# A change to a kernel

A Trainium2 kernel in raw Bass. Each change is traced through the code before it is run; then its result is given, and at the end why.

## The inputs

From the reference program:

~~~python
kernel_name = 'mk_gnn_resnorm_d4_gnn_r32_080f7c'
~~~

The reference program's inputs, by name, type and shape:

~~~text
x: float32 [50000, 160]
src: int32 [50000]
dst: int32 [50000]
edge_attr_16: float32 [50000, 16]
edge_attr_3: float32 [50000, 3]
edge_attr_4: float32 [50000, 4]
edge_attr_64: float32 [50000, 64]
edge_attr_8: float32 [50000, 8]
node_vec1: float32 [50000, 1]
L0_gnn_ln1_w0: float32 [64]
L0_gnn_ln1_b0: float32 [64]
L0_gnn_ln1_w1: float32 [32]
L0_gnn_ln2_w0: float32 [64]
L0_gnn_ln2_b0: float32 [64]
L0_gnn_ln2_w1: float32 [32]
L0_gnn_msrc_ws: float32 [64, 64]
L0_gnn_msrc_wv: float32 [32, 32]
L0_gnn_mdst_ws: float32 [64, 64]
L0_gnn_mdst_bs: float32 [64]
L0_gnn_mdst_wv: float32 [32, 32]
L0_gnn_rw1: float32 [64, 64]
L0_gnn_rb1: float32 [64]
L0_gnn_rg1: float32 [64]
L0_gnn_rbe1: float32 [64]
L0_gnn_rw2: float32 [64, 64]
L0_gnn_rb2: float32 [64]
L0_gnn_rg2: float32 [64]
L0_gnn_rbe2: float32 [64]
L0_gnn_rw3: float32 [64, 224]
L0_gnn_roff: float32 [224]
L0_gnn_lin_ws: float32 [96, 128]
L0_gnn_lin_bs: float32 [128]
L0_gnn_lin_wv: float32 [128, 32]
L0_gnn_alpha_dot: float32 [8, 8]
L0_gnn_proj_ws: float32 [64, 64]
L0_gnn_proj_bs: float32 [64]
L0_gnn_proj_wv: float32 [32, 32]
L0_gnn_f1_ws: float32 [64, 192]
L0_gnn_f1_bs: float32 [192]
L0_gnn_f1_wv: float32 [32, 64]
L0_gnn_f2_ws: float32 [128, 64]
L0_gnn_f2_bs: float32 [64]
L0_gnn_f2_wv: float32 [64, 32]
L1_gnn_Wfc1: float32 [16, 64]
L1_gnn_Wfc2: float32 [64, 192]
L1_gnn_Wsc0: float32 [64, 64]
L1_gnn_Wsc1: float32 [32, 32]
L1_gnn_Wl1_0: float32 [64, 64]
L1_gnn_Wl1_1: float32 [32, 32]
L1_gnn_Wl2_s: float32 [96, 64]
L1_gnn_Wl2_v: float32 [96, 32]
L1_gnn_Wa: float32 [96, 1]
L2_gnn_sc_w0: float32 [64, 64]
L2_gnn_sc_w1: float32 [32, 32]
L2_gnn_lin1_w0: float32 [64, 64]
L2_gnn_lin1_w1: float32 [32, 32]
L2_gnn_fc_w1: float32 [8, 64]
L2_gnn_fc_w2: float32 [64, 192]
L2_gnn_lin2_w0: float32 [96, 64]
L2_gnn_lin2_w1: float32 [96, 32]
L2_gnn_lin3_w: float32 [96, 1]
L3_gnn_lin1_ws: float32 [64, 64]
L3_gnn_lin1_wv: float32 [32, 32]
L3_gnn_fc_w1: float32 [64, 64]
L3_gnn_fc_w2: float32 [64, 224]
L3_gnn_sc_ws: float32 [64, 96]
L3_gnn_sc_wv: float32 [32, 32]
L3_gnn_lin2_ws: float32 [96, 96]
L3_gnn_lin2_wv: float32 [128, 32]
~~~

## The kernel

This version passes the check below. Parts that the changes do not touch are left out, as marked.

~~~python
from contextlib import ExitStack
import numpy as np
import concourse.bass as bass
from concourse import mybir
F32 = mybir.dt.float32
I32 = mybir.dt.int32
ALU = mybir.AluOpType
ACT = mybir.ActivationFunctionType
AX_X = mybir.AxisListType.X
P = 128
CHUNK = 512
TILES = CHUNK // P
C0, C1 = 64, 32
D = C0 + 3 * C1
XS = 4 * C0
XD = 4 * D
# ... lines 17 to 22 left out
SUM_COLS = (SUMS, EROW, EROW, AGG)
# ... lines 24 to 70 left out
    def __init__(self, sem, unit=1, credit=2):
        self.sem, self.unit, self.count, self.credit = sem, unit, credit, credit
    def after(self, n):
        return (n + self.count) * self.unit
# ... lines 75 to 78 left out
        self.g, self.slot, self.quad, self.half, self.quarter = g, k % 2, k % 4, half, quarter
def pipeline(eng, chunks, stages):
    most = max(d for _, d in stages)
    lead = most + (-most) % 4
    rounds = (chunks - lead) // 4
    def static(t):
        for stage, d in stages:
            if 0 <= t - d < chunks:
                stage(Step(t - d, t - d, (t - d) // 2, (t - d) // 4))
    for t in range(lead):
        static(t)
    with eng.Fori(0, rounds) as i:
        for k in range(4):
            for stage, d in stages:
                c = lead + k - d
                stage(Step(i * 4 + c, c, i * 2 + c // 2, i + c // 4))
    for t in range(lead + 4 * rounds, chunks + most):
        static(t)
def ahead(g, k, chunks):
    return min(g + k, chunks) if type(g) is int else g + k
def gnn_kernel(nc, inp, out):
    chunks = inp["x"].shape[0]
# ... lines 101 to 103 left out
    def sb(name, shape, dt=F32, own=None):
        return (own or ctx).enter_context(nc.sbuf_tensor(name, shape, dt))
    def two(name, shape, dt=F32, own=None):
        return [sb(f"{name}_{k}", shape, dt, own) for k in range(2)]
# ... lines 108 to 118 left out
    with ctx:
        src_table, dst_table = dram("src_table", [nodes, D]), dram("dst_table", [nodes, D])
# ... lines 121 to 129 left out
        def W(name, rows=None, cols=None):
            r, c = SHAPES[name]
            r0, r1 = rows or (0, r)
# ... lines 133 to 138 left out
        idx = two("edge_idx", [P, 2 * TILES], I32)
# ... lines 140 to 147 left out
        work, y = two("work", [P, TILES, D]), two("y", [P, TILES, D])
# ... lines 149 to 164 left out
        ready = signal("ready", 1, 1)
        attr_in = slots("attr_in", 16)
        idx_in = slots("idx_in", 16)
        edge_in = slots("edge_in", 48)
        rows_in, rows_b_in = slots("rows_in", 64, 0), slots("rows_b_in", 64, 0)
# ... lines 170 to 184 left out
        mid_step, pre_step, sum_step = signal("mid_step"), signal("pre_step"), signal("sum_step")
# ... lines 186 to 209 left out
            def did(self, _):
                self.n += 1
                return self.n
            def after(self, n):
                return self.sig.after(self.first + n)
# ... lines 215 to 218 left out
        def precompute(eng, *values):
            for v in values:
                if type(v) is not int:
                    eng.compute_val(v)
# ... lines 223 to 232 left out
        def segment_matrix(dve, slot, chain):
            return chain.did(dve.tensor_tensor(
                seg[slot][:], dst_row[slot][:],
                spread(idx[slot][:, TILES:], 2, [P, TILES, P]), ALU.is_equal).then_inc(chain.sem, 1))
        def messages(dve, chain, es, ev, w, attr6, to, with_scalar, crossed):
# ... lines 238 to 246 left out
            outer = chain.did(dve.tensor_tensor(view(0, C0), w[:, :, 64:128], es, ALU.mult).then_inc(chain.sem, 1))
            dot = chain.did(dve.tensor_tensor(view3(1), ev[:, :, 0:3], spread(e1[:, :, 0:3], 3, four), ALU.mult).then_inc(chain.sem, 1))
            if with_scalar:
                s0 = chain.did(dve.tensor_tensor(view(2, C0), es, e0.broadcast_to([P, TILES, C0]), ALU.mult).then_inc(chain.sem, 1))
# ... lines 251 to 253 left out
            if with_scalar:
                dve.wait_ge(chain.sem, chain.after(s0))
                chain.did(dve.tensor_tensor(m[:, :, 0:C0], w[:, :, 0:64], view(2, C0), ALU.mult).then_inc(chain.sem, 1))
                dve.wait_ge(chain.sem, chain.after(v0))
                v3 = chain.did(dve.tensor_tensor(vec_to, part(128, 160), view3(3), ALU.mult).then_inc(chain.sem, 1))
            else:
                chain.did(dve.tensor_tensor(m[:, :, 0:C0], w[:, :, 0:64], es, ALU.mult).then_inc(chain.sem, 1))
# ... lines 261 to 264 left out
            chain.did(dve.tensor_tensor(
                outer_to, spread(view(0, C0), 2, [P, TILES, 3, C0]),
                spread(e1[:, :, 0:3], 3, [P, TILES, 3, C0]), ALU.mult).then_inc(chain.sem, 1))
            dve.wait_ge(chain.sem, chain.after(dot))
            last = chain.did(dve.tensor_tensor(m[:, :, 64:96], w[:, :, 160:192], view3(1)[:, :, 0], ALU.mult).then_inc(chain.sem, 1))
# ... lines 270 to 281 left out
        def mix(pe, to, of, w_s, w_v, cols=P):
# ... lines 283 to 289 left out
        def edge_layer(layer):
            fan, radial_scale, w_cols, parts, v_at = LAYERS[layer]
            crossed = layer == 3
            table, scalars = e_rows[layer], inp[f"scal_e{layer}"]
            steps = 10 + 4 * crossed
            SEG = (4, 5, 0, 4)
            with ExitStack() as own, nc.Block() as block:
# ... lines 297 to 301 left out
                def _(sp):
                    def load_edges(s):
# ... lines 304 to 306 left out
                        sp.dma_start(idx[s.slot][:], inp["edge_idx"][bass.ds(s.g, 1)].rearrange("o p t -> (o p) t")) \
                            .then_inc(idx_in[s.slot].sem, 16)
# ... lines 309 to 311 left out
                        sp.wait_ge(mid_step.sem, mid_step.after((s.g - 1) * steps))
# ... lines 313 to 322 left out
                def _(pool):
                    def gather(s):
                        precompute(pool, idx_in[s.slot].after(s.half + 1), mid_step.after((s.g - 3) * steps))
                        pool.wait_ge(ready.sem, 1)
                        pool.wait_ge(idx_in[s.slot].sem, idx_in[s.slot].after(s.half + 1))
                        pool.wait_ge(mid_step.sem, mid_step.after((s.g - 3) * steps))
                        for t in range(TILES):
# ... lines 330 to 332 left out
                            ).then_inc(rows_in[s.slot].sem, 16)
                    pipeline(pool, chunks, [(gather, 0)])
                @block.tensor
                def _(pe):
# ... lines 337 to 343 left out
                    def weights(s):
                        pe.wait_ge(hid_sb.sem, hid_sb.after(s.g + 1))
                        pe.wait_ge(w_sb.sem, w_sb.after(s.g))
                        for k in range(2):
                            last = pe.matmul(psum[:, 2 + k, 0:2 * w_cols], hid_p[:, k * P:(k + 1) * P],
                                             W(f"fc2_{layer}"), start=True, stop=True)
                        last.then_inc(w_mm.sem, 1)
                    def sums(s):
                        pe.wait_ge(mid_step.sem, mid_step.after((s.g + 1) * steps))
# ... lines 353 to 379 left out
                def _(act):
# ... lines 381 to 385 left out
                    def weights(s):
                        if crossed:
                            act.wait_ge(rows_in[s.slot].sem, rows_in[s.slot].after(s.half + 1))
                            act.activation(erow[s.quad][:, :, EROW:EROW + 64], erow[s.quad][:, :, 1 + C0:1 + C0 + 64],
                                           ACT.Copy).then_inc(wrap_sb.sem, 1)
                        act.wait_ge(w_mm.sem, w_mm.after(s.g + 1))
                        act.wait_ge(mid_step.sem, mid_step.after((s.g - 1) * steps))
                        act.activation(radial[s.slot][:, :, 0:w_cols].rearrange("p (b t) c -> p b t c", b=2),
                                       psum[:, 2:4, 0:2 * w_cols].rearrange("p b (t c) -> p b t c", t=2), ACT.Copy) \
                            .then_inc(w_sb.sem, 1)
# ... lines 396 to 407 left out
                def _(dve):
                    def prepare(s):
# ... lines 410 to 412 left out
                        dve.wait_ge(idx_in[s.slot].sem, idx_in[s.slot].after(s.half + 1))
                        dve.wait_ge(agg_mm.sem, agg_mm.after(parts * (s.g - 1)))
                        segment_matrix(dve, s.slot, chain)
                        dve.wait_ge(rows_in[s.slot].sem, rows_in[s.slot].after(s.half + 1))
                        chain.did(dve.tensor_tensor(
                            attr[s.slot][:], attr[s.slot][:],
                            erow[s.quad][:, :, 0:1].broadcast_to([P, TILES, 6]), ALU.mult).then_inc(chain.sem, 1))
                        chain.end()
                    def message(s):
# ... lines 422 to 449 left out
        def join(layer):
            cols, table = SUM_COLS[layer], seg_rows[layer]
# ... lines 452 to 483 left out
        def load_nodes(sp, s, table, done, steps, pre_steps, turned=None):
            precompute(sp, done.after((s.g - 3) * steps), pre_step.after((s.g - 1) * pre_steps))
            sp.wait_ge(ready.sem, 1)
            sp.wait_ge(done.sem, done.after((s.g - 3) * steps))
# ... lines 488 to 490 left out
            sp.dma_start(idx[s.slot][:, 0:TILES], row_of_dram[bass.ds(s.g * CHUNK, CHUNK), :]
                         .rearrange("(p t) o -> p (t o)", t=TILES)).then_inc(idx_in[s.slot].sem, 16)
            sp.dma_start(xin[s.quad][:], table[bass.ds(s.g, 1)].rearrange("o p c -> (o p) c")) \
                .then_inc(node_in[s.slot].sem, 16)
        def gather_sums(pool, s, layer, done, steps):
            precompute(pool, idx_in[s.slot].after(s.half + 1), done.after((s.g - 3) * steps))
            pool.wait_ge(ready.sem, 1)
            pool.wait_ge(idx_in[s.slot].sem, idx_in[s.slot].after(s.half + 1))
            pool.wait_ge(done.sem, done.after((s.g - 3) * steps))
            for t in range(TILES):
# ... lines 501 to 503 left out
                ).then_inc(rows_in[s.slot].sem, 16)
        def store_nodes(sp, s, table):
# ... lines 506 to 508 left out
            sp.dma_start(table[bass.ds(s.g, 1)].rearrange("o p c -> (o p) c"), xo[s.quad][:]) \
                .then_inc(node_out[s.quad].sem, 16)
# ... lines 511 to 526 left out
        def final_sums(dve, s, chain, tail):
# ... lines 528 to 531 left out
            if tail is not None:
                dve.wait_ge(node_out[s.quad].sem, node_out[s.quad].after(s.quarter))
                dve.wait_ge(ets_sb.sem, ets_sb.after(s.g - 3))
                chain.did(dve.tensor_copy(xo[s.quad][:, XD:], tail).then_inc(chain.sem, 1))
        def root(pool, s, at, n, done, steps, sig, later=0):
            precompute(pool, done.after((s.g + 1) * steps - later))
            pool.wait_ge(ready.sem, 1)
            pool.wait_ge(done.sem, done.after((s.g + 1) * steps - later))
# ... lines 540 to 558 left out
        def turn_out(pe, s, to):
# ... lines 560 to 563 left out
            turn(pe, to, xo[s.quad]).then_inc(xt3_mm.sem, 1)
# ... lines 565 to 581 left out
        def node_layer(layer):
            table = x_rows[layer]
# ... lines 584 to 592 left out
            with nc.Block() as block:
                @block.sync
                def _(sp):
                    def store_out(s):
# ... lines 597 to 599 left out
                        sp.dma_start(out[bass.ds(s.g * CHUNK, CHUNK), :].rearrange("(p t) c -> p t c", t=TILES),
                                     work[s.slot][:]).then_inc(out_out[s.slot].sem, 16)
# ... lines 602 to 613 left out
                def _(pe):
                    def front(s):
# ... lines 616 to 619 left out
                        turn(pe, TURN, xin[s.quad]).then_inc(xt_mm.sem, 1)
# ... lines 621 to 629 left out
                    pipeline(pe, chunks, stages)
                @block.scalar
                def _(act):
# ... lines 633 to 636 left out
                    def gates(s):
                        st = stats[s.quad]
# ... lines 639 to 648 left out
                    def norm_out(s):
                        st = stats[s.quad]
                        act.wait_ge(bias_sb.sem, bias_sb.after(s.g + 1))
                        act.wait_ge(out_out[s.slot].sem, out_out[s.slot].after(s.half))
                        for t in range(TILES):
                            last = act.activation(work[s.slot][:, t, :], yq[s.quad][:, t, :], ACT.Identity,
# ... lines 655 to 662 left out
                    pipeline(act, chunks, stages)
                @block.gpsimd
                def _(pool):
                    pipeline(pool, chunks, [
                        (lambda s: gather_sums(pool, s, layer, sum_step, sum_steps), 0),
                        (lambda s: root(pool, s, 32, TILES, sum_step, sum_steps, root2_sb), 2)])
                @block.vector
                def _(dve):
                    def before(s):
                        chain = Chain(pre_step, s.g, pre_steps)
                        dve.wait_ge(chain.sem, chain.after(0))
                        st, sums, attrs = stats[s.quad], agg[s.quad], xin[s.quad][:, XD:XD + TILES]
                        dve.wait_ge(node_in[s.slot].sem, node_in[s.slot].after(s.half + 1))
                        dve.wait_ge(rows_in[s.slot].sem, rows_in[s.slot].after(s.half + 1))
                        dve.wait_ge(sum_step.sem, sum_step.after((s.g - 1) * sum_steps))
                        if layer == 1:
                            chain.did(dve.tensor_tensor(st[:, coef:coef + 4], sums[:, :, 0], xin[s.quad][:, XD + TILES:],
# ... lines 680 to 716 left out
                    def combine(s):
                        chain = Chain(sum_step, s.g, sum_steps)
                        dve.wait_ge(chain.sem, chain.after(0))
                        st, x, sums = stats[s.quad], xin[s.quad], agg[s.quad]
                        attrs, yy = x[:, XD:XD + TILES], yq[s.quad]
                        dve.wait_ge(pre_step.sem, pre_step.after((s.g + 1) * pre_steps))
                        dve.wait_ge(norm_sb.sem, norm_sb.after(s.g - 3))
                        if layer < 3:
# ... lines 725 to 734 left out
                            for t in range(TILES):
                                k = k1[:, t:t + 1]
                                chain.did(dve.scalar_tensor_tensor(
                                    yy[:, t, 0:C0], by_tile(flat[:, sc_s(s):sc_v(s)])[:, t, :], k, by_tile(x[:, 0:XS])[:, t, :],
                                    ALU.mult, ALU.add).then_inc(chain.sem, 1))
                                one.append(chain.did(dve.scalar_tensor_tensor(
                                    yy[:, t, C0:].rearrange("p (i c) -> p i c", i=3),
                                    by_part(flat[:, sc_v(s):sc_v(s) + 3 * P])[:, :, t, :], k, by_part(x[:, XS:XD])[:, :, t, :],
                                    ALU.mult, ALU.add).then_inc(chain.sem, 1)))
                            for t in range(TILES):
                                dve.wait_ge(chain.sem, chain.after(one[t]))
                                k = chain.did(dve.scalar_tensor_tensor(
                                    yy[:, t, :], sums[:, t, 1:D + 1], k2[:, t:t + 1], yy[:, t, :], ALU.mult, ALU.add).then_inc(chain.sem, 1))
                        else:
# ... lines 749 to 751 left out
                            chain.did(dve.tensor_tensor(yy[:, :, 0:C0], g[:, :, 0:64], by_tile(x[:, 0:XS]), ALU.add).then_inc(chain.sem, 1))
                            dve.wait_ge(chain.sem, chain.after(k))
                            zv = z[:, :, 96:].rearrange("p t (i c) -> p i t c", i=3)
                            k = chain.did(dve.tensor_tensor(zv, zv, spread(g[:, :, 64:96], 1, [P, 3, TILES, C1]),
                                                            ALU.mult).then_inc(chain.sem, 1))
                            dve.wait_ge(chain.sem, chain.after(k))
                            k = chain.did(dve.tensor_tensor(yy[:, :, C0:].rearrange("p t (c i) -> p i t c", i=3), zv,
# ... lines 759 to 762 left out
                    pipeline(dve, chunks, [(combine, 1), (lambda s: final_bias(dve, s), 2), (before, 0)])
# ... lines 764 to 767 left out
            for sig in (*node_in, *idx_in, *rows_in):
# ... lines 769 to 778 left out
        def node_pre():
            pre_steps, scale_steps = 2 * TILES + 4, 2 * TILES + 2
            with ExitStack() as own, nc.Block() as block:
                tables = two("tables", [P, 2, TILES, D], own=own)
                where = two("where", [P, 2 * TILES], I32, own=own)
                normed, squares = two("normed", [P, XD], own=own), two("squares", [P, XD - XS], own=own)
                @block.sync
                def _(sp):
                    def load(s):
# ... lines 788 to 791 left out
                        sp.dma_start(xin[s.quad][:], x_rows[0][bass.ds(s.g, 1)].rearrange("o p c -> (o p) c")) \
                            .then_inc(pre_in[s.slot].sem, 16)
                    def store(s):
# ... lines 795 to 797 left out
                        for k, table in enumerate((src_table, dst_table)):
                            sp.dma_start(table[bass.ds(s.g * CHUNK, CHUNK), :].rearrange("(p t) c -> p t c", t=TILES),
                                         tables[s.slot][:, k]).then_inc(table_out[s.slot].sem, 16)
                    def load_place(s):
# ... lines 802 to 804 left out
                        sp.dma_start(where[s.slot][:], place_dram[bass.ds(s.g, 1)].rearrange("o p t -> (o p) t")) \
                            .then_inc(place_in[s.slot].sem, 16)
                    pipeline(sp, chunks, [(load, 0), (load_place, 1), (store, 3)])
# ... lines 808 to 810 left out
                def _(dve):
                    def statistics(s):
                        chain = Chain(pre_step, s.g, pre_steps)
                        dve.wait_ge(chain.sem, chain.after(0))
                        st, x = stats[s.quad], xin[s.quad]
# ... lines 816 to 828 left out
                    def scale(s):
                        chain = Chain(scale_step, s.g, scale_steps)
                        dve.wait_ge(chain.sem, chain.after(0))
                        st, x, n = stats[s.quad], xin[s.quad], normed[s.slot]
# ... lines 833 to 847 left out
                    pipeline(dve, chunks, [(statistics, 0), (scale, 1)])
                @block.gpsimd
                def _(pool):
                    def place(s):
# ... lines 852 to 854 left out
                        for t in range(0, 2):
                            pool.indirect_dma_start(
                                row_of_dram, bass.IndirectOffsetOnAxis(where[s.slot][:, t:t + 1], 0),
                                where[s.slot][:, TILES + t:TILES + t + 1], None, bounds_check=nodes - 1, oob_is_err=False,
                            ).then_inc(placed[s.slot].sem, 16)
                    pipeline(pool, chunks, [
                        (lambda s: root(pool, s, 32, 2 * TILES, pre_step, pre_steps, root_sb), 0), (place, 1)])
# ... lines 862 to 864 left out
                def _(pe):
# ... lines 866 to 882 left out
                    pipeline(pe, chunks, [(front, 0), (back, 0)])
                @block.scalar
                def _(act):
# ... lines 886 to 889 left out
                    def back(s):
# ... lines 891 to 893 left out
                        act.activation(tables[s.slot][:, :, :, 0:C0],
                                       psum[:, b, :].rearrange("p (k t c) -> p k t c", k=2, t=TILES), ACT.Copy)
                        v = flat[:, (b + 1) * 512:(b + 1) * 512 + 768].rearrange("p (i k t c) -> p k i t c", i=3, k=2, t=TILES)
                        for k in range(2):
                            last = act.activation(tables[s.slot][:, k, :, C0:].rearrange("p t (i c) -> p i t c", i=3),
                                                  v[:, k], ACT.Copy)
                        last.then_inc(table_sb.sem, 1)
                    pipeline(act, chunks, [(front, 0), (back, 0)])
            for sig in (xt_mm, xt_sb, sc_mm, table_sb, root_sb):
                sig.passed(chunks)
            for sig in (*pre_in, *table_out, *place_in, *placed):
                sig.passed(chunks // 2)
# ... lines 906 to 919 stand in the diff
                pen, lg = two("pen", [HEADS, CHUNK], own=own), two("lg", [HEADS, CHUNK], own=own)
                VAR, SECOND = 2 * P, 2 * P
                @block.sync
                def _(sp):
                    def load_scalars(s):
# ... lines 925 to 927 left out
                        sp.dma_start(scal_e[s.slot][:], inp["scal_e3"][bass.ds(s.g, 1)].rearrange("o f e -> (o f) e")) \
                            .then_inc(hid_in[s.slot].sem, 16)
                    def load_vectors(s):
                        precompute(sp, mid_step.after((s.g - 3) * steps), var2_step.after((s.g - 1) * 4))
                        sp.wait_ge(ready.sem, 1)
                        sp.wait_ge(mid_step.sem, mid_step.after((s.g - 3) * steps))
                        sp.wait_ge(var2_step.sem, var2_step.after((s.g - 1) * 4))
# ... lines 935 to 943 stand in the diff
                        precompute(sp, fmax_sb.after(s.g - 1))
                        sp.wait_ge(ready.sem, 1)
                        sp.wait_ge(fmax_sb.sem, fmax_sb.after(s.g - 1))
                        sp.dma_start(pen[s.slot][:], pen_dram[0, bass.ds(s.g * CHUNK, CHUNK)].partition_broadcast(HEADS)) \
                            .then_inc(pre_in[s.slot].sem, 16)
                    def store_values(s):
# ... lines 950 to 952 left out
                        sp.dma_start(values_dram[bass.ds(s.g * CHUNK, CHUNK), :].rearrange("(t p) c -> p t c", p=P),
                                     gate_v[s.slot][:]).then_inc(values_out[s.slot].sem, 16)
                    def store_tops(s):
                        precompute(sp, fmax_sb.after(s.g + 1), logit_sb.after(s.g + 1))
                        sp.wait_ge(ready.sem, 1)
                        sp.wait_ge(fmax_sb.sem, fmax_sb.after(s.g + 1))
                        sp.wait_ge(logit_sb.sem, logit_sb.after(s.g + 1))
# ... lines 960 to 983 stand in the diff
                    def root_first(s):
                        if type(s.g) is int and s.g < 2:
# ... lines 986 to 989 left out
                    def root(s):
                        both = type(s.g) is not int or s.g + 2 < chunks
                        precompute(pool, var1_step.after(ahead(s.g, 3, chunks)), var2_step.after((s.g + 1) * 4))
                        pool.wait_ge(ready.sem, 1)
# ... lines 994 to 1000 stand in the diff
                        for k in range(2):
                            last = pe.transpose(psum[:, 6, to + k * P:to + (k + 1) * P], of[:, k * P:(k + 1) * P], ident)
                        last.then_inc(sig.sem, 1)
                    def r1(s):
# ... lines 1005 to 1010 left out
                    def r2(s):
# ... lines 1012 to 1017 left out
                    def h1(s):
# ... lines 1019 to 1024 left out
                    def h2(s):
# ... lines 1026 to 1039 left out
                    def messages_t(s):
                        pe.wait_ge(mid_step.sem, mid_step.after((s.g + 1) * steps))
# ... lines 1042 to 1048 left out
                    def weights(s, r):
                        if r == 0:
                            pe.wait_ge(silu2_sb.sem, silu2_sb.after(s.g + 1))
                        pe.wait_ge(w_sb.sem, w_sb.after(2 * s.g + r))
                        pe.matmul(psum[:, 7, 0:448], u_2[:, r * P:(r + 1) * P], W("w3"), start=True, stop=True) \
                            .then_inc(w_mm.sem, 1)
                    def values(s, r):
                        if r == 0:
                            pe.wait_ge(agg_sb.sem, agg_sb.after(4 * s.g + 4))
                        pe.wait_ge(val_sb.sem, val_sb.after(2 * s.g + r))
                        for t in range(2):
                            cut, to = slice((2 * r + t) * P, (2 * r + t + 1) * P), 224 * t
                            pe.matmul(psum[:, 3, to:to + 128], mid_t[0:97, 0, cut], W("lin_s"), start=True, stop=True)
                            for i in range(3):
                                last = pe.matmul(psum[:, 3, to + 128 + 32 * i:to + 160 + 32 * i],
                                                 mid_t[:, 1 + i, cut], W("lin_v"), start=True, stop=True)
                        last.then_inc(val_mm.sem, 1)
                    def logits(s):
# ... lines 1067 to 1069 left out
                        pe.wait_ge(logit_sb.sem, logit_sb.after(s.g))
                        for t in range(TILES):
                            last = pe.transpose(psum[0:HEADS, 2, t * P:(t + 1) * P],
# ... lines 1073 to 1082 stand in the diff
                        precompute(act, root_sb.after(root_n), mm.after(s.g))
                        act.wait_ge(ready.sem, 1)
                        act.wait_ge(root_sb.sem, root_sb.after(root_n))
# ... lines 1086 to 1100 left out
                    def messages_t(s):
# ... lines 1102 to 1106 left out
                    def values(s, r):
                        if r == 0:
                            act.wait_ge(values_out[s.slot].sem, values_out[s.slot].after(s.half))
                            act.wait_ge(leaky_step.sem, leaky_step.after((s.g - 1) * 3))
                        act.wait_ge(val_mm.sem, val_mm.after(2 * s.g + r + 1))
                        ps, two_ = psum[:, 3, 0:448].rearrange("p (t c) -> p t c", t=2), slice(2 * r, 2 * r + 2)
                        act.activation(alpha_th[s.slot][:, two_], ps[:, :, 0:64], ACT.Tanh, scale=0.5)
                        act.activation(alpha[s.slot][:, two_], ps[:, :, 0:64], ACT.Copy)
                        act.activation(gate_v[s.slot][:, two_, 0:64], ps[:, :, 64:128], ACT.Copy)
                        act.activation(gate_v[s.slot][:, two_, 64:].rearrange("p t (c i) -> p t i c", i=3),
                                       ps[:, :, 128:].rearrange("p t (i c) -> p t i c", i=3), ACT.Copy) \
                            .then_inc(val_sb.sem, 1)
                    def logits(s):
# ... lines 1120 to 1122 left out
                    pipeline(act, chunks, [
                        (lambda s: roots_all(s, 48, all_2, r2_mm, all2_sb, s.g + 3), 3),
                        (lambda s: roots_all(s, 44, all_1, r1_mm, all1_sb, s.g + 1), 1),
                        (lambda s: squares(s, 4, 0, h1_mm, h1_t, sq_1, sq1_sb, ln1_step, 1, v1_mm), 0),
# ... lines 1127 to 1134 stand in the diff
                        dve.wait_ge(v1_mm.sem, v1_mm.after(s.g + 1))
                        dve.wait_ge(all1_sb.sem, all1_sb.after(s.g - 1))
                        dve.tensor_scalar(stats[s.slot][:, 32:36], psum[:, 4, VAR:VAR + 4], 1e-5, None, ALU.add).then_inc(var1_step.sem, 1)
                    def var2(s):
                        chain = Chain(var2_step, s.g, 4)
                        dve.wait_ge(chain.sem, chain.after(0))
                        st, v = stats[s.slot], attr[s.quad][:, :, 1:4]
# ... lines 1142 to 1151 left out
                    def ln1(s):
# ... lines 1153 to 1156 left out
                    def ln2(s):
# ... lines 1158 to 1166 left out
                        chain.did(dve.tensor_tensor(
                            attr[s.quad][:, :, 1:6], attr[s.quad][:, :, 1:6],
                            spread(stats[s.slot][:, 52:56], 2, [P, TILES, 5]), ALU.mult).then_inc(chain.sem, 1))
                        chain.end()
# ... lines 1171 to 1184 stand in the diff
                        messages(dve, chain, e[:, :, 0:C0], e[:, :, C0:].rearrange("p t (i c) -> p t i c", i=5),
                                 radial[s.slot], attr[s.quad],
                                 (mid[s.slot], mv[:, :, :, 0:64], mv[:, :, :, 64:96], mv[:, :, :, 96:128]), False, True)
                        chain.end()
                    def leaky(s):
# ... lines 1190 to 1196 left out
                        k = chain.did(dve.tensor_tensor(leaky_x[:], leaky_x[:], spread(W("adot"), 1, [P, TILES, C0]), ALU.mult).then_inc(chain.sem, 1))
                        dve.wait_ge(chain.sem, chain.after(k))
                        chain.did(dve.tensor_reduce(lg_rows[s.slot][:], leaky_x[:].rearrange("p t (h k) -> p (t h) k", k=8),
                                                    AX_X, ALU.add).then_inc(chain.sem, 1))
                        chain.end()
                    def weights(s, r):
                        dve.wait_ge(w_mm.sem, w_mm.after(2 * s.g + r + 1))
                        dve.tensor_tensor(radial[s.slot][:, 2 * r:2 * r + 2, :],
                                          psum[:, 7, 0:448].rearrange("p (t c) -> p t c", t=2),
                                          spread(W("offsets"), 1, [P, 2, 224]), ALU.add).then_inc(w_sb.sem, 1)
                    def running_max(s):
                        dve.wait_ge(logit_sb.sem, logit_sb.after(s.g + 1))
# ... lines 1209 to 1212 left out
                                               fm[1 - s.slot][:, CHUNK - 1:CHUNK], ALU.add, ALU.max) \
                            .then_inc(fmax_sb.sem, 1)
# ... lines 1215 to 1222 stand in the diff
                sig.passed(chunks)
            for sig, n in ((w_mm, 2), (w_sb, 2), (val_mm, 2), (val_sb, 2), (agg_mm, 4), (agg_sb, 4),
                           (mid_step, steps), (var2_step, 4), (ln2_step, 2), (leaky_step, 3)):
                sig.passed(n * chunks)
            for sig in (*idx_in, *hid_in, *attr_in, *pre_in, *rows_in, *rows_b_in, *values_out, *tops_out):
                sig.passed(chunks // 2)
        def edge_softmax():
            with ExitStack() as own, nc.Block() as block:
                pen, lg, ex, bx = (two(n, [HEADS, CHUNK], own=own)
                                   for n in ("pen_back", "logits", "differences", "exponentials"))
                res = two("res_0", [P, TILES, SUMS], own=own)
                where = two("where_back", [P, 2 * TILES], I32, own=own)
                @block.sync
                def _(sp):
                    def load(s):
# ... lines 1238 to 1241 left out
                        sp.dma_start(idx[s.slot][:], inp["edge_idx"][bass.ds(c, 1)].rearrange("o p t -> (o p) t")) \
                            .then_inc(idx_in[s.slot].sem, 16)
                        load_dst_row(sp, s.slot, c).then_inc(edge_in[s.slot].sem, 16)
                        sp.dma_start(lg[s.slot][:], logit_dram[:, bass.ds(c * CHUNK, CHUNK)]) \
                            .then_inc(edge_in[s.slot].sem, 16)
                        sp.dma_start(fm[s.slot][:], fmax_dram[:, bass.ds(c * CHUNK, CHUNK)]) \
                            .then_inc(edge_in[s.slot].sem, 16)
                        sp.dma_start(pen[s.slot][:], pen_dram[0, bass.ds(c * CHUNK + 1, CHUNK)].partition_broadcast(HEADS)) \
                            .then_inc(vec_in[s.slot].sem, 16)
                        precompute(sp, mid_step.after((s.g - 1) * 2))
                        sp.wait_ge(ready.sem, 1)
                        sp.wait_ge(mid_step.sem, mid_step.after((s.g - 1) * 2))
                        sp.dma_start(gate_v[s.slot][:], values_dram[bass.ds(c * CHUNK, CHUNK), :]
                                     .rearrange("(t p) c -> p t c", p=P)).then_inc(values_in[s.slot].sem, 16)
                    def load_place(s):
# ... lines 1257 to 1259 left out
                        sp.dma_start(where[s.slot][:], place_dram[bass.ds(s.g, 1)].rearrange("o p t -> (o p) t")) \
                            .then_inc(place_in[s.slot].sem, 16)
                    pipeline(sp, chunks, [
# ... lines 1263 to 1266 left out
                def _(pool):
                    def place(s):
# ... lines 1269 to 1271 left out
                        for t in range(2, 4):
                            pool.indirect_dma_start(
                                row_of_dram, bass.IndirectOffsetOnAxis(where[s.slot][:, t:t + 1], 0),
                                where[s.slot][:, TILES + t:TILES + t + 1], None, bounds_check=nodes - 1, oob_is_err=False,
                            ).then_inc(placed[s.slot].sem, 16)
                    pipeline(pool, chunks, [(place, 0)])
# ... lines 1278 to 1280 left out
                def _(dve):
                    def maxima(s):
# ... lines 1283 to 1286 left out
                        dve.wait_ge(idx_in[s.slot].sem, idx_in[s.slot].after(s.half + 1))
# ... lines 1288 to 1296 left out
                    def weigh(s):
                        chain = Chain(mid_step, s.g, 2)
# ... lines 1299 to 1303 left out
                        for at, n in ((0, 8), (64, 12)):
                            chain.did(dve.tensor_tensor(
                                m[:, :, at:at + HEADS * n].rearrange("p t (h k) -> p t h k", h=HEADS),
                                v[:, :, at:at + HEADS * n].rearrange("p t (h k) -> p t h k", h=HEADS),
                                spread(m[:, :, D:D + HEADS], 3, [P, TILES, HEADS, n]), ALU.mult).then_inc(chain.sem, 1))
                        chain.end()
                    pipeline(dve, chunks, [(maxima, 0), (weigh, 1)])
                @block.scalar
                def _(act):
# ... lines 1313 to 1316 left out
                    def copy(s):
                        act.wait_ge(xt_mm.sem, xt_mm.after(s.g + 1))
                        act.wait_ge(sc_mm.sem, sc_mm.after(s.g - 1))
                        act.activation(aux[s.slot][:, :, D:D + HEADS],
# ... lines 1321 to 1327 left out
                    pipeline(act, chunks, [(exponentials, 0), (copy, 0), (sums, 1)])
                @block.tensor
                def _(pe):
# ... lines 1331 to 1339 left out
                    def sums(s):
                        pe.wait_ge(mid_step.sem, mid_step.after((s.g + 1) * 2))
# ... lines 1342 to 1346 left out
                    pipeline(pe, chunks, [(turn, 0), (sums, 1)])
# ... lines 1348 to 1350 left out
            mid_step.passed(2 * chunks)
            for sig in (*idx_in, *edge_in, *vec_in, *values_in, *sums_out, *place_in, *placed):
                sig.passed(chunks // 2)
        def node_first():
# ... lines 1355 to 1358 left out
            with ExitStack() as own, nc.Block() as block:
                shares, scaled = two("shares", [P, XD], own=own), two("scaled", [P, XD], own=own)
                squares, base = two("squares_1", [P, XD - XS], own=own), [sb(f"base_{k}", [P, XW], own=own) for k in range(4)]
                first = two("first", [P, XD], own=own)
                tanh_s, tanh_g = sb("tanh_s", [P, CHUNK], own=own), sb("tanh_g", [P, 2 * P], own=own)
                hid_s, hid_v = sb("hid_s", [P, CHUNK], own=own), sb("hid_v", [P, 6 * P], own=own)
                xt1 = sb("xt1", [P, XD], own=own)
                @block.sync
                def _(sp):
                    pipeline(sp, chunks, [
                        (lambda s: load_nodes(sp, s, x_rows[0], mid_step, x1_steps, den_steps), 0),
# ... lines 1370 to 1375 left out
                def _(pe):
# ... lines 1377 to 1433 left out
                    def outputs(s):
                        read = mid_step.after(ahead(s.g, 3, chunks) * x1_steps - (x1_steps - 2))
# ... lines 1436 to 1439 left out
                        pe.wait_ge(mid_step.sem, read)
                        pe.matmul(flat[:, SCA:SCA + XS], ident, W("f2_b"), start=True, stop=False)
                        for t in range(TILES):
                            pe.matmul(flat[:, SCA + t * C0:SCA + (t + 1) * C0], hid_s[:, t * P:(t + 1) * P], W("f2_s"),
# ... lines 1444 to 1450 left out
                    pipeline(pe, chunks, [(turn_last, 5), (turn_norm, 2), (outputs, 3), (hidden, 2), (turn_sums, 0),
                                          (mix_last, 5), (project, 0)])
                @block.scalar
                def _(act):
# ... lines 1455 to 1468 left out
                    pipeline(act, chunks, [
# ... lines 1470 to 1472 left out
                def _(pool):
                    pipeline(pool, chunks, [
                        (lambda s: gather_sums(pool, s, 0, mid_step, x1_steps), 0),
                        (lambda s: root(pool, s, v_at, 2 * TILES, mid_step, x1_steps, root_sb), 2),
                        (lambda s: root(pool, s, 32, TILES, sum_step, sum_steps, root2_sb, 1), 4)])
                @block.vector
                def _(dve):
                    def divide(s):
                        chain = Chain(pre_step, s.g, den_steps)
                        dve.wait_ge(chain.sem, chain.after(0))
                        sums, to, st, x = agg[s.quad], shares[s.slot], stats[s.quad], xin[s.quad]
                        dve.wait_ge(node_in[s.slot].sem, node_in[s.slot].after(s.half + 1))
                        dve.wait_ge(rows_in[s.slot].sem, rows_in[s.slot].after(s.half + 1))
                        dve.wait_ge(xt_mm.sem, xt_mm.after(s.g - 1))
                        r, n = sums[:, :, D:D + HEADS], st[:, n_at:n_at + 4]
# ... lines 1488 to 1497 left out
                        chain.did(dve.tensor_tensor(
                            to[:, 0:XS].rearrange("p (t h k) -> p t h k", t=TILES, h=HEADS),
                            sums[:, :, 0:C0].rearrange("p t (h k) -> p t h k", h=HEADS),
                            spread(r, 3, [P, TILES, HEADS, 8]), ALU.mult).then_inc(chain.sem, 1))
                        for i in range(3):
                            chain.did(dve.tensor_tensor(
                                to[:, XS + i * P:XS + (i + 1) * P].rearrange("p (t h k) -> p t h k", t=TILES, h=HEADS),
                                sums[:, :, C0:D].rearrange("p t (h k i) -> p t h k i", h=HEADS, i=3)[:, :, :, :, i],
# ... lines 1506 to 1532 left out
                    def scale(s):
# ... lines 1534 to 1538 left out
                        dve.wait_ge(mid_step.sem, mid_step.after((s.g + 1) * x1_steps))
# ... lines 1540 to 1596 left out
        def setup():
# ... lines 1598 to 1601 left out
            with ExitStack() as own, nc.Block() as block:
# ... lines 1603 to 1616 left out
                def _(pool):
                    parts = 2 * TILES
                    for k in range(parts):
                        r = slice(k * P // parts, (k + 1) * P // parts)
                        pool.dma_start(w_all[r], inp["weights"][r]).then_inc(weights_in[k % 2].sem, 16)
                @block.sync
                def _(sp):
# ... lines 1624 to 1636 left out
                    for table, width in zip(seg_rows, SUM_COLS):
                        sp.dma_start(table[nodes + tiles:, :], nothing[:, 0:width]).then_inc(setup_out.sem, 16)
# ... lines 1639 to 1653 left out
                def _(dve):
# ... lines 1655 to 1713 left out
                    for n, (norm, weights, bias, width) in enumerate(folds):
                        for a in range(0, width, 256):
                            k += 1
                            dve.wait_ge(setup_mm.sem, setup_mm.after(k))
                            chain.did(dve.tensor_copy(W(weights, cols=(a, a + 256)), psum[:, n + a // 256, 0:256]).then_inc(chain.sem, 1))
# ... lines 1719 to 1721 left out
                    for norm, weights in (("norm1", "sd_v"), ("norm2", "f1_v")):
                        chain.did(dve.tensor_scalar(W(weights), W(weights), W(norm, cols=(130, 131)), None, ALU.mult).then_inc(chain.sem, 1))
# ... lines 1724 to 1745 left out
def kernel(**inputs):
# ... lines 1747 to 1751 left out
    inp = {name: nc.dram_tensor(f"in_{name}", a.shape, mybir.dt.from_np(a.dtype), kind="ExternalInput").ap()
# ... lines 1753 to 1758 left out
def layout(inputs):
# ... lines 1760 to 1762 left out
    chunks, tiles = nodes // CHUNK, nodes // P
# ... lines 1764 to 1768 left out
    before = np.append(np.int32(-1), dst[:-1])
    tail = np.zeros(P - 1, dst.dtype)
    first, last = dst[::P], dst[P - 1::P]
# ... lines 1772 to 1885 left out
~~~

## The check

Each version is built for the chip and then run in the instruction-level simulator with its race detector on. The run must end, and the outputs must be finite and agree with the reference within bounds. A version can fail by a data race, a semaphore race, a deadlock, NaN or inf, wrong values, a read of memory that it has not written, or a refusal by the build. The simulator fills memory that was never written with NaN and refuses most reads of bytes that still belong to an earlier tile.

## Change 1, to the kernel above

~~~diff
--- before.py
+++ after.py
@@ -906,14 +906,14 @@
             pre_step.passed(pre_steps * chunks)
             scale_step.passed(scale_steps * chunks)
         def edge_logits():
-            steps = 2 + 8 + 4
+            steps = 1 + 8 + 4
             with ExitStack() as own, nc.Block() as block:
                 h1_t, h2_t = two("h1_t", [P, 2 * P], own=own), two("h2_t", [P, 2 * P], own=own)
                 sq_1, sq_2, all_1, all_2, x_1, x_2, u_1, u_2 = (
                     sb(n, [P, 2 * P], own=own)
                     for n in ("sq_1", "sq_2", "all_1", "all_2", "x_1", "x_2", "u_1", "u_2"))
                 vec_sq = two("vec_sq", [P, TILES, 3], own=own)
-                e_ext = two("e_ext", [P, TILES, C0 + 5 * C1], own=own)
+                e_ext = [sb(f"e_ext_{k}", [P, TILES, C0 + 5 * C1], own=own) for k in range(4)]
                 mid, mid_t = two("mid", [P, TILES, 97 + 3 * P], own=own), sb("mid_t", [P, 4, CHUNK], own=own)
                 alpha, alpha_th = two("alpha", [P, TILES, C0], own=own), two("alpha_th", [P, TILES, C0], own=own)
                 leaky_x, lg_rows = sb("leaky_x", [P, TILES, C0], own=own), two("lg_rows", [P, TILES * HEADS], own=own)
@@ -935,9 +935,9 @@
                         sp.dma_start(attr[s.quad][:], inp["vec"][bass.ds(s.g * CHUNK, CHUNK), :]
                                      .rearrange("(t p) c -> p t c", p=P)).then_inc(attr_in[s.slot].sem, 16)
                     def load_indices(s):
-                        precompute(sp, mid_step.after((s.g - 1) * steps))
+                        precompute(sp, rows_b_in[s.slot].after(s.half))
                         sp.wait_ge(ready.sem, 1)
-                        sp.wait_ge(mid_step.sem, mid_step.after((s.g - 1) * steps))
+                        sp.wait_ge(rows_b_in[s.slot].sem, rows_b_in[s.slot].after(s.half))
                         sp.dma_start(idx[s.slot][:], inp["edge_idx"][bass.ds(s.g, 1)].rearrange("o p t -> (o p) t")) \
                             .then_inc(idx_in[s.slot].sem, 16)
                     def load_penalties(s):
@@ -960,24 +960,33 @@
                         for table, what in ((logit_dram, lg), (fmax_dram, fm)):
                             sp.dma_start(table[:, bass.ds(s.g * CHUNK, CHUNK)], what[s.slot][:]) \
                                 .then_inc(tops_out[s.slot].sem, 16)
-                    pipeline(sp, chunks, [(load_scalars, 0), (load_vectors, 1), (load_indices, 2), (load_penalties, 5),
-                                          (store_values, 6), (store_tops, 7)])
+                    pipeline(sp, chunks, [(load_scalars, 0), (load_vectors, 1), (load_indices, 2), (load_penalties, 6),
+                                          (store_values, 7), (store_tops, 8)])
                     for k in range(2):
                         sp.wait_ge(values_out[k].sem, values_out[k].after(chunks // 2))
                         sp.wait_ge(tops_out[k].sem, tops_out[k].after(chunks // 2))
                 @block.gpsimd
                 def _(pool):
                     def gather(s):
-                        precompute(pool, idx_in[s.slot].after(s.half + 1), mid_step.after((s.g - 1) * steps))
+                        precompute(pool, idx_in[s.slot].after(s.half + 1), mid_step.after((s.g - 3) * steps))
                         pool.wait_ge(ready.sem, 1)
                         pool.wait_ge(idx_in[s.slot].sem, idx_in[s.slot].after(s.half + 1))
-                        pool.wait_ge(mid_step.sem, mid_step.after((s.g - 1) * steps))
-                        for table, to, first, sig in ((src_table, work, 0, rows_in), (dst_table, y, TILES, rows_b_in)):
-                            for t in range(TILES):
-                                pool.indirect_dma_start(
-                                    to[s.slot][:, t, :], None, table,
-                                    bass.IndirectOffsetOnAxis(idx[s.slot][:, first + t:first + t + 1], 0),
-                                ).then_inc(sig[s.slot].sem, 16)
+                        pool.wait_ge(mid_step.sem, mid_step.after((s.g - 3) * steps))
+                        for t in range(TILES):
+                            pool.indirect_dma_start(
+                                e_ext[s.quad][:, t, 0:D], None, src_table,
+                                bass.IndirectOffsetOnAxis(idx[s.slot][:, t:t + 1], 0),
+                            ).then_inc(rows_in[s.slot].sem, 16)
+                    def gather_add(s):
+                        precompute(pool, rows_in[s.slot].after(s.half + 1))
+                        pool.wait_ge(ready.sem, 1)
+                        pool.wait_ge(rows_in[s.slot].sem, rows_in[s.slot].after(s.half + 1))
+                        for t in range(TILES):
+                            pool.indirect_dma_start(
+                                e_ext[s.quad][:, t, 0:D], None, dst_table,
+                                bass.IndirectOffsetOnAxis(idx[s.slot][:, TILES + t:TILES + t + 1], 0),
+                                compute_op=ALU.add,
+                            ).then_inc(rows_b_in[s.slot].sem, 16)
                     def roots(s, a, b):
                         st = stats[s.slot]
                         pool.tensor_tensor(st[:, 12 + a:12 + b], st[:, a:b], power[:, a - 32:b - 32], ALU.pow).then_inc(root_sb.sem, 1)
@@ -994,7 +1003,7 @@
                         pool.wait_ge(var1_step.sem, var1_step.after(ahead(s.g, 3, chunks)))
                         pool.wait_ge(var2_step.sem, var2_step.after((s.g + 1) * 4))
                         roots(s, 32 if both else 36, 44)
-                    pipeline(pool, chunks, [(gather, 3), (root_first, 0), (root, 2)])
+                    pipeline(pool, chunks, [(gather_add, 4), (gather, 3), (root_first, 0), (root, 2)])
                 @block.tensor
                 def _(pe):
                     def spread_roots(s, of, to, sig):
@@ -1073,10 +1082,10 @@
                                                 lg_rows[s.slot][:, t * HEADS:(t + 1) * HEADS], ident)
                         last.then_inc(logit_mm.sem, 1)
                     pipeline(pe, chunks, [
-                        (r2, 3), (r1, 1), (h1, 0), (h2, 2), (logits, 6), (messages_t, 5),
+                        (r2, 3), (r1, 1), (h1, 0), (h2, 2), (logits, 7), (messages_t, 6),
                         (lambda s: variance(s, sq_1, 4, sq1_sb, v1_mm), 0), (lambda s: variance(s, sq_2, 5, sq2_sb, v2_mm), 2),
-                        (lambda s: values(s, 0), 5), (lambda s: weights(s, 0), 3),
-                        (lambda s: values(s, 1), 5), (lambda s: weights(s, 1), 3)])
+                        (lambda s: values(s, 0), 6), (lambda s: weights(s, 0), 4),
+                        (lambda s: values(s, 1), 6), (lambda s: weights(s, 1), 3)])
                 @block.scalar
                 def _(act):
                     def roots_all(s, at, to, mm, sig, root_n):
@@ -1127,8 +1136,8 @@
                         (lambda s: squares(s, 5, 1, h2_mm, h2_t, sq_2, sq2_sb, ln2_step, 2, v2_mm), 2),
                         (lambda s: silu(s, x_2, u_2, 4, ln2_step, 2, w_mm, 2, silu2_sb), 3),
                         (lambda s: silu(s, x_1, u_1, 2, ln1_step, 1, h2_mm, 1, silu1_sb), 1),
-                        (logits, 6), (messages_t, 5),
-                        (lambda s: values(s, 0), 5), (lambda s: values(s, 1), 5)])
+                        (logits, 7), (messages_t, 6),
+                        (lambda s: values(s, 0), 6), (lambda s: values(s, 1), 6)])
                 @block.vector
                 def _(dve):
                     def var1(s):
@@ -1171,14 +1180,11 @@
                     def message(s):
                         chain = Chain(mid_step, s.g, steps)
                         dve.wait_ge(chain.sem, chain.after(0))
-                        dve.wait_ge(rows_in[s.slot].sem, rows_in[s.slot].after(s.half + 1))
                         dve.wait_ge(rows_b_in[s.slot].sem, rows_b_in[s.slot].after(s.half + 1))
                         dve.wait_ge(w_sb.sem, w_sb.after(2 * s.g + 2))
                         dve.wait_ge(agg_mm.sem, agg_mm.after(4 * (s.g - 1)))
-                        e = e_ext[s.slot]
-                        chain.did(dve.tensor_tensor(e[:, :, 0:D], work[s.slot][:], y[s.slot][:], ALU.add).then_inc(chain.sem, 1))
-                        k = chain.did(dve.tensor_tensor(e[:, :, D:], work[s.slot][:, :, C0:C0 + 64],
-                                                        y[s.slot][:, :, C0:C0 + 64], ALU.add).then_inc(chain.sem, 1))
+                        e = e_ext[s.quad]
+                        k = chain.did(dve.tensor_copy(e[:, :, D:], e[:, :, C0:C0 + 64]).then_inc(chain.sem, 1))
                         dve.wait_ge(ln2_step.sem, ln2_step.after((s.g + 1) * 2))
                         dve.wait_ge(chain.sem, chain.after(k))
                         mv = mid[s.slot][:, :, 97:97 + 3 * P].rearrange("p t (i c) -> p t i c", i=3)
@@ -1215,8 +1221,8 @@
                     for k in range(2):
                         dve.memset(mid[k][:, :, 96:97], 1.0)
                     pipeline(dve, chunks, [
-                        (ln2, 3), (ln1, 1), (message, 4), (var1, 0), (var2, 2),
-                        (lambda s: weights(s, 0), 3), (leaky, 5), (lambda s: weights(s, 1), 3), (running_max, 6)])
+                        (ln2, 3), (ln1, 1), (message, 5), (var1, 0), (var2, 2),
+                        (lambda s: weights(s, 0), 3), (leaky, 6), (lambda s: weights(s, 1), 3), (running_max, 7)])
             root_sb.passed(2 + chunks)
             for sig in (h1_mm, h2_mm, v1_mm, v2_mm, r1_mm, r2_mm, sq1_sb, sq2_sb, all1_sb, all2_sb, silu1_sb, silu2_sb,
                         logit_mm, logit_sb, fmax_sb, var1_step, ln1_step):
~~~

### Trace

1. The hunks in order.
 - `steps` goes from 14 to 13 (`1 + 8 + 4`), and `e_ext` from two buffers to four of [P, 4, 224] F32.
 - `load_indices` waits on `rows_b_in[s.slot]` instead of `mid_step` before it refills `idx[s.slot]`.
 - On the sync engine `load_penalties`, `store_values` and `store_tops` move from delays 5, 6, 7 to 6, 7, 8.
 - `gather` now writes `e_ext[s.quad][:, t, 0:D]` and waits for `mid_step` of chunk s-4. A new `gather_add` accumulates `dst_table` rows onto the same bytes. Gpsimd stages become `(gather_add, 4), (gather, 3), (root_first, 0), (root, 2)`.
 - On the tensor engine `logits` goes to 7, `messages_t` to 6, both `values` to 6, `weights(s, 0)` from 3 to 4, while `weights(s, 1)` stays at 3. This touches PSUM bank 7, `w_mm` and `w_sb`.
 - On the scalar engine `logits` goes to 7, `messages_t` and `values` to 6.
 - `message` loses two adds and the `rows_in` wait, and gains a `tensor_copy`. On the vector engine `message` goes to 5, `leaky` to 6, `running_max` to 7; both `weights` stay at 3.

2. Step count. The old `message` issued two adds plus what `messages` issues, for `2 + 8 + 4`. The new one issues a single `tensor_copy` plus the same call with the same flags. One chain entry fewer gives 13, so `mid_step` stays consistent with `sig.passed(n * chunks)`, which uses `steps`.

3. Does the accumulate see landed rows? `gather` issues four DMAs, each adding 16 to `rows_in[s.slot]`, whose unit is 64 with credit 0. For chunk 0, `rows_in[0].after(0 + 1)` asks for the full 64 beyond the earlier count. The Trainium skill on DMA says an accumulating DMA must wait for the earlier DMA's semaphore, and that accumulation belongs to the gpsimd queue. Both hold here. The four adds go to four different `t` slices, and within one DMA each partition is named once. Closed by `pool.wait_ge(rows_in[s.slot].sem, rows_in[s.slot].after(s.half + 1))`.

4. Is `idx` refilled too early? Chunk 2 reuses slot 0 at sync round 4. It waits `rows_b_in[0].after(1)`, which is all four `gather_add` DMAs of chunk 0, themselves issued after all four plain gathers of chunk 0 had landed. Both column halves of `idx[0]` are then finished with. The gpsimd order at round 4 is `gather_add(0)` then `gather(1)`, and `gather_add(0)` needs only round 3 work. No cycle arises from this wait.

5. Is `e_ext` reused too early? Chunk 4 takes quad 0, and `gather(4)` waits `mid_step.after(1 * 13)`, which is the end of chunk 0's `message`. In `message`, `rows_b_in[s.slot].after(s.half + 1)` implies that `rows_in` also completed, so dropping the `rows_in` wait is covered. The copy reads columns 64..127 and writes 160..223, which do not overlap, and the later reads wait on `k`. Closed by those two waits.

6. Next the split of the two `weights` stages on the tensor engine. `pipeline` runs, in each round t, the stages in list order with chunk t - d. The queue order of the `weights` calls is therefore:
 - round 3: `weights(-1, 0)` is skipped by `0 <= t - d`; `weights(0, 1)` is issued.
 - round 4: `weights(0, 0)`, then `weights(1, 1)`.
 - round 5: `weights(1, 0)`, then `weights(2, 1)`.
 So the second half of chunk 0 comes before its first half. In the old list both stood at 3, giving (0,0), (0,1), (1,0), (1,1).

7. What does `weights(0, 1)` wait for? With r = 1 it skips `silu2_sb`. It executes `pe.wait_ge(w_sb.sem, w_sb.after(2 * s.g + r))`, which is `w_sb.after(1)`. By `after`, that is 1 + count, where count carries the credit and everything passed by earlier blocks. It therefore asks for one increment of `w_sb` made inside `edge_logits`. Could the credit satisfy it? The credit is added into `count` as well, since `self.count` starts at `credit`, so `after(0)` is the level at block start and `after(1)` is one above it. Credit does not help.

8. Who makes that increment? In this block `w_sb` is incremented by the vector engine's `weights(s, r)`, at `.then_inc(w_sb.sem, 1)`. The vector list has both calls at delay 3, so its first is `weights(0, 0)` in round 3. It first executes `dve.wait_ge(w_mm.sem, w_mm.after(2 * s.g + r + 1))`, which is `w_mm.after(1)`. That needs one `w_mm` increment from this block.

9. Who makes the `w_mm` increment? It is `.then_inc(w_mm.sem, 1)` on the matmul inside the tensor engine's `weights`. The first such matmul in queue order belongs to `weights(0, 1)`, which sits behind its own wait for `w_sb.after(1)`. No earlier tensor engine stage of rounds 0 to 3 shown in the list carries `w_mm`: `r2`, `r1`, `h1` and `h2` name no signal there, and `variance` is handed other signals in the printed lines. Some of their bodies are left out, but `w_mm` must total 2 per chunk by `(w_mm, 2)` in the `passed` list, and the two `weights` calls already supply both.

10. Do both engines truly reach those waits? Vector round 3 runs `ln2(0)`, `ln1(2)`, no `message`, `var1(3)`, `var2(1)`, then `weights(0, 0)`. Tensor round 3 runs `r2(0)`, `r1(2)`, `h1(3)`, `h2(1)`, `variance` of chunks 3 and 1, then `weights(0, 1)`. If an earlier wait in these rounds holds, the run stalls there; if not, it stalls here. The waits form a cycle: tensor on `w_sb`, vector on `w_mm`, neither movable by another engine. The scalar engine's `silu` receives `w_mm` only as a thing to wait on and adds nothing.

11. Does anything fail before round 3? The legality of `compute_op=ALU.add` in an indirect gather into SBUF is supported by the skill's line that accumulation is a gpsimd DMA feature. The growth of `e_ext` is 2 * 4 * 224 * 4 = 7168 bytes per partition; the full total cannot be formed from what is printed. The four-tile slices `0:D` fit inside 224 columns.

12. The remaining delays. `load_penalties(s)` in round s + 6 waits `fmax_sb.after(s - 1)`, meaning `running_max(s - 2)`, which is round s + 5. This is live. `radial` slot 0 is read by `message(0)` in vector round 5 and rewritten by `weights(2, 0)` later in the same round, with `message` earlier in the list and on the same engine. This is not reached in any case.

13. Weighing. The gather and accumulate rework is ordered by its semaphores. The delay 4 on `weights(s, 0)` against 3 on `weights(s, 1)` reverses the halves and closes a cycle for chunk 0 on every schedule. The forecast is a hang in `edge_logits`, with the tensor engine on `w_sb` and the vector engine on `w_mm`.

Verdict before the run: it deadlocks (chance of passing: 2 in 100).

### Result

The version deadlocked.

~~~text
DeadlockException: Deadlock detected!
simulate(): machine quiescent with 11 timeline(s) still parked — deadlock:
  Core 0: PE waits for ACT, ACT waits for PE.
  The program has branches, so an instruction said to be still to come may never run.
  Core 0: PE is stuck at I-2533 (Matmult, kernel.py:1062): w_sb (Sem148) is 96 and must be >= 97. ACT I-11636 (Activation, kernel.py:393) would add 1, but comes 843 instructions after I-3869, where ACT is stuck; 57 more instructions would add to it.
  Core 0: ACT is stuck at I-3869 (EventSemaphore, just before kernel.py:1103): h1_mm (Sem175) is 100 and must be >= 101. PE I-2550 (Matmult, kernel.py:1033) would add 1, but comes 11 instructions after I-2533, where PE is stuck; 9 more instructions would add to it.
  Core 0: PL is stuck at I-2122 (EventSemaphore, just before kernel.py:992): var1_step (Sem187) is 100 and must be >= 101. DVE I-4728 (TensorScalarPtr, kernel.py:1146) would add 1, but comes 10 instructions after I-4710, where DVE is stuck; 9 more instructions would add to it.
  Core 0: DVE is stuck at I-4710 (TensorTensor, kernel.py:1210): w_mm (Sem147) is 96 and must be >= 97. PE I-2533 (Matmult, kernel.py:1062) would add 1, but PE is stuck at it; 57 more instructions would add to it.
  Core 0: SP is stuck at I-1575 (EventSemaphore, just before kernel.py:935): mid_step (Sem153) is 96 and must 
~~~

## Trying a fix

Steps 6 to 9 found it. PE stuck at `w_sb` 96 of 97 is the `weights(0, 1)` matmul; DVE stuck at `w_mm` 96 of 97 is its `weights(0, 0)`. The ACT, PL and SP lines follow. The half-0 delay must match half 1 and DVE's 3.

~~~diff
--- before.py
+++ after.py
@@ -1085,5 +1085,5 @@
                         (r2, 3), (r1, 1), (h1, 0), (h2, 2), (logits, 7), (messages_t, 6),
                         (lambda s: variance(s, sq_1, 4, sq1_sb, v1_mm), 0), (lambda s: variance(s, sq_2, 5, sq2_sb, v2_mm), 2),
-                        (lambda s: values(s, 0), 6), (lambda s: weights(s, 0), 4),
+                        (lambda s: values(s, 0), 6), (lambda s: weights(s, 0), 3),
                         (lambda s: values(s, 1), 6), (lambda s: weights(s, 1), 3)])
                 @block.scalar
~~~

Delay 3 for both halves gives the tensor queue (0,0), (0,1), (1,0), (1,1), the order in which the vector engine consumes them. The other moved stages wait only on work of earlier rounds or of earlier stages in their round. The remaining risk is behind the hang: the accumulating gather, `radial` rewritten right after `message` on one engine, and the space of four `e_ext` buffers, though the build already passed. Chance of passing: 90 in 100.

The patched version failed with a data race.

~~~text
RaceCondition: Single-core race (core 0)
WRITE(radial_1) without proper synchronization with prior op READ(radial_1) which is DVE instruction #4837, but this WRITE is only synchronized with DVE instructions through #4836.
Prior Instruction I-5809 : DVE TensorTensor wait:S[mid_step]>=1343 out=[dt.float32@mid_1_set+193:[[1924, 128], [481, 4], [128, 3], [1, 32]]] in=[dt.float32@radial_1_set+192:[[896, 128], [224, 4], [0, 3], [1, 32]], dt.float32@tmp_2_set:[[384, 128], [1, 384]]] op=AluOpType.mult  update:S[mid_step]++1
Current Instruction I-5811 : DVE TensorTensor wait:S[w_mm]>=291 out=[dt.float32@radial_1_set:[[896, 128], [1, 448]]] in=[dt.float32@banks_set+3584:[[4096, 128], [1, 448]], dt.float32@w_all_set+2126:[[9552, 128], [0, 2], [1, 224]]] op=AluOpType.add  update:S[w_sb]++1
~~~

### A second try, on top of the first

The hang is gone; a race it hid now shows. `w_mm` 291 is 96 + 2 * 97 + 1, so I-5811 is vector `weights(97, 0)`. I-5809 waits `mid_step` 1343 and makes 1344 = 96 + 96 * 13: the last multiply of `message(95)`, reading `radial_1`. Change 1 moved `message` from 4 to 5, so `message(s - 2)` and the rewrite by `weights(s, 0)` share round s + 3. Nothing waits for that last read; in this round `var1(100)` and `var2(98)` have likely run out of chunks, and the waits of `var2` could have covered it. Queue order alone is not enough. The repair needs the end of `message(s - 2)`, `mid_step.after((s.g - 1) * steps)`, before the first half is written. A wait there keeps all delays, and the second half follows it on the same engine.

~~~diff
--- before.py
+++ after.py
@@ -1207,4 +1207,6 @@
                         chain.end()
                     def weights(s, r):
+                        if r == 0:
+                            dve.wait_ge(mid_step.sem, mid_step.after((s.g - 1) * steps))
                         dve.wait_ge(w_mm.sem, w_mm.after(2 * s.g + r + 1))
                         dve.tensor_tensor(radial[s.slot][:, 2 * r:2 * r + 2, :],
~~~

For chunk 97 the wait asks for 96 + 96 * 13 = 1344, exactly the increment of I-5809. `message` stands earlier in the same vector round, so the wait is always met, and later `mid_step` increments come from the same engine after it. For chunks 0 and 1 it is at or below 96 and passes. The remaining risk is another hazard of the shifted stages in the last rounds, or the extra register value in the loop. Chance of passing: 88 in 100.

The patched version passed the check.

The pass confirms the wait on the end of `message(s - 2)` together with half 0 back at 3; it was not run on a chip. The patch cures the race. No stage of the change besides half 0 is undone. That `var1(100)` and `var2(98)` had run out of chunks was a guess at left-out lines, marked likely, and stays unproven. The first try's sentence on what the other moved stages wait for rests in part on left-out bodies too; that no run after it deadlocked agrees with it.

## Why change 1 failed

Two rules decide the case, and both come from the code and its counts. The counts of `w_mm` and `w_sb` fix the order half 0, half 1; before the change both halves stood at 3 on both engines, so each wait had its producer ahead of it. A chip would hang too: the skill's hang page lists unsatisfiable semaphore waits as a cause, and these can never be met.

The second rule is for a two-slot buffer that one engine's compute instructions both read and rewrite, as the vector engine does with `radial` in `edge_logits`: the write for chunk s has to be ordered after the last read for chunk s - 2, by a wait that can be met only once that read has completed or by an explicit drain between them. With `message` at 4, `message(s - 1)` stood ahead of `weights(s, 0)` in vector round s + 3. Its opening `dve.wait_ge(chain.sem, chain.after(0))` waited for all of `message(s - 2)`. That protected `radial` without a wait of its own. At delay 5 that wait comes one round too late for the write.

The trace in hindsight. The forecast was right. Steps 6 to 9 decided it: `weights(0, 1)` first, `w_sb.after(1)`, then `w_mm.after(1)`. Step 9 inferred from `(w_mm, 2)` that unprinted bodies do not add to `w_mm`; the message names the parked matmul as the next adder. Step 10 left open whether an earlier wait would hold; PE and DVE did reach these two waits. Step 12 left the reuse of `radial` to order on the vector queue. It saw the right pair of stages, and the run after the first try showed that order alone falls short, at chunks 95 and 97.

To carry over. When a change moves pipeline delays of stages that share one counted semaphore, write out the per-round issue order of each engine and check that no wait has its producer queued behind it, directly or through the waits of other engines. For each buffer that a moved stage reads, check too that a wait or an explicit drain still orders its next write after the last read, also on the same engine and in the last rounds.
